# A change to a kernel

A Trainium2 kernel in Tile for eight cores. Each change is traced through the code before it is run; then its result is given, and at the end why.

## The inputs

From the reference program:

~~~python
kernel_name = 'mk_adj_preln_d1_adj_r2_febfc6'
_drawn_inputs = setup_float32
def setup_float32(seed: int=0):
    np.random.seed(seed)
    _w = jnp.asarray
    def _rec_inputs():
        import jax
        import jax.numpy as jnp
        _gk = jax.random.key(0)
        x = -0.0005207 + 1.001 * jax.random.normal(jax.random.fold_in(_gk, 1), (4096, 128), jnp.float32)
        _w = (1.0 + jnp.arange(4096, dtype=jnp.float32)) ** (-0.5)
        _w = _w / _w.mean()
        _pij = jnp.clip(0.000976562 * _w[:, None] * _w[None, :], 0.0, 1.0)
        _a = jax.random.uniform(jax.random.fold_in(_gk, 2), (4096, 4096)) < _pij
        _a = jnp.logical_or(_a, jnp.eye(4096, dtype=bool))
        _af = _a.astype(jnp.float32)
        adj = _af
        return (x, adj)
    x, adj = _rec_inputs()
    def _L0_gnn_setup():
        import jax, jax.numpy as jnp
        import numpy as np
        EPS = 1e-08
        NEG = -10000000000.0
        def _l2norm(v):
            n = jnp.sqrt(jnp.sum(v * v, axis=-1, keepdims=True))
            return v / jnp.maximum(n, EPS)
        key = jax.random.key(0)
        k1, k2, k3 = jax.random.split(key, 3)
        N, M, D = (4096, 4096, 128)
        x = jax.random.normal(k1, (N, D), dtype=jnp.float32)
        y = jax.random.normal(k2, (M, D), dtype=jnp.float32)
        adj = (jax.random.uniform(k3, (N, M)) < 0.02).astype(jnp.float32)
        adj = adj.at[jnp.arange(N), jnp.arange(N) % M].set(1.0)
        return {'x': x, 'y': y, 'adj': adj}
    _L0_gnn_all = _L0_gnn_setup()
    _L0_gnn_in = {k: v for k, v in _L0_gnn_all.items() if k in ('y',)}
    del _L0_gnn_all
    return {'x': x, 'adj': adj, 'L0_gnn_y': _L0_gnn_in['y']}
def setup_float32(seed=0):
    import zlib
    import numpy as np
    out = dict(_drawn_inputs(seed))
    spreads = {}
    factors = {}
    for name, (base, spread) in spreads.items():
        noise = np.random.default_rng([zlib.crc32(name.encode()), seed]).standard_normal(out[name].shape)
        drawn = base * np.exp(spread * noise) if base else spread * noise
        out[name] = jnp.asarray(drawn.astype(out[name].dtype))
    for name, factor in factors.items():
        out[name] = (out[name] * factor).astype(out[name].dtype)
    return out
def setup_inputs():
    return {k: jnp.asarray(v).astype(jnp.bfloat16) for k, v in setup_float32(0).items()}
~~~

## The kernel

This version passes the check below.

~~~python
import math
from concourse import mybir
from concourse.libnrt import PhysicalAddress, get_dma_mask_from_physical, logical_to_physical_core_id
from concourse.masks import make_identity
BF = mybir.dt.bfloat16
F32 = mybir.dt.float32
ALU = mybir.AluOpType
ACTF = mybir.ActivationFunctionType
N, D, R = 4096, 128, 8
Q = N // R
J = Q // 128
T = N // 128
NY = 4
TY = T // NY
LC = NY - 1
TA = 4
GROUPS = (((0, 2), (2, 2), (4, 4)), ((0, 2), (2, 2), (4, 4)))
LAST = TY
HALF = LAST // 2
STEPS = T - LAST + 2 * HALF
NA = (T - LAST) // TA
TINY = 2.0 ** -60
def input_shard_spec():
    return {
        "x": (("core_a", "core_b", "hbm"), None),
        "adj": (("core_a", "core_b", "hbm"), None),
    }
def kernel(tc, ins, outs):
    nc = tc.nc
    with (
        tc.sbuf_pool(name="const", bufs=1) as cp,
        tc.sbuf_pool(name="work", bufs=10) as wp,
        tc.psum_pool(name="ps_acc", bufs=1) as pacc,
        tc.psum_pool(name="ps_s", bufs=3) as pss,
        tc.psum_pool(name="ps_m", bufs=2) as psm,
    ):
        with tc.manual_schedule():
            body(tc, nc, ins["x"], ins["adj"], ins["L0_gnn_y"], outs[0], cp, wp, pacc, pss, psm)
def body(tc, nc, x, adj, y, out, cp, wp, pacc, pss, psm):
    x_sb = cp.tile([128, J, D], BF, name="x_sb")
    kT0 = cp.tile([128, 1, TY * 128], BF, name="kT0")
    kT12 = cp.tile([128, 1, 2 * TY * 128], BF, name="kT12")
    kT = [kT0, kT12[:, :, 0:TY * 128], kT12[:, :, TY * 128:]]
    adjT = [cp.tile([128, TA, Q], BF, name=f"adjT{c}") for c in range(NA)]
    adjH = [cp.tile([128, LAST, 256], BF, name=f"adjH{h}") for h in range(2)]
    yb = [cp.tile([128, TY, D + 1], BF, name=f"yb{c}") for c in range(NY)]
    nc.sync.dma_start(out=x_sb[:].rearrange("p (h i) d -> p h i d", h=2),
                      in_=x[:, :].rearrange("(h p i) d -> p h i d", h=2, p=128))
    def load_keys(c):
        nc.sync.dma_start_transpose(out=kT[c][:], in_=y[c * TY * 128:(c + 1) * TY * 128, :])
    def load_mask(a):
        nc.sync.dma_start_transpose(out=adjT[a][:], in_=adj[:, a * TA * 128:(a + 1) * TA * 128])
    def load_rows(g):
        k, n = LC * TY + g * h0, h0
        nc.sync.dma_start(out=yb[LC][:, g * n:g * n + n, 0:D], in_=y[k * 128:(k + n) * 128, :].rearrange("(u p) d -> p u d", p=128))
    h0 = TY // 2
    nc.vector.memset(yb[LC][:, :, D:D + 1], 2.0)
    load_keys(0)
    nc.sync.dma_start_transpose(out=kT12[:], in_=y[TY * 128:LC * TY * 128, :])
    load_mask(0)
    load_mask(1)
    load_rows(0)
    load_mask(2)
    load_rows(1)
    for a in range(3, NA):
        load_mask(a)
    for h in range(2):
        nc.sync.dma_start_transpose(out=adjH[h][:], in_=adj[h * 256:h * 256 + 256, NA * TA * 128:])
    nc.scalar.preload_act_table_set("natural_log_exp_and_others")
    zeros = cp.tile([128, Q], BF, name="zeros")
    nc.vector.memset(zeros[:], 0.0)
    every = [[cp.tile([128, n, 2, D], BF, name=f"every{h}{k}") for k, (_, n) in enumerate(GROUPS[h])] for h in range(2)]
    mine = [e[0][:, 0] for e in every]
    for e in every[0]:
        nc.vector.memset(e[:], 0.0)
    ident = cp.tile([128, 128], BF, name="ident")
    make_identity(nc, ident[:])
    ones = cp.tile([128, 1], BF, name="ones")
    nc.gpsimd.memset(ones[:], 1.0)
    mean_w = cp.tile([128, 128], BF, name="mean_w")
    nc.gpsimd.memset(mean_w[:], TINY / N)
    fall = cp.tile([128, D + 1], BF, name="fall")
    nc.gpsimd.memset(fall[:, D:D + 1], 2.0 * TINY)
    ln_half = cp.tile([128, 1], F32, name="ln_half")
    nc.gpsimd.memset(ln_half[:], -math.log(2.0))
    half = cp.tile([128, TY], F32, name="half")
    nc.gpsimd.memset(half[:], -0.5)
    for c in range(LC):
        nc.gpsimd.memset(yb[c][:, :, D:D + 1], 2.0)
    for e in every[1]:
        nc.gpsimd.memset(e[:], 0.0)
    st = cp.tile([128, J, 6], F32, name="st")
    mv = cp.tile([128, J, 2], F32, name="mv")
    veps = cp.tile([128, J], F32, name="veps")
    vs = cp.tile([128, J], F32, name="vs")
    ss = cp.tile([128, J], F32, name="ss")
    lnq = cp.tile([128, J], F32, name="lnq")
    rq = cp.tile([128, J], F32, name="rq")
    rstd = cp.tile([128, J], F32, name="rstd")
    cc = cp.tile([128, J, D], BF, name="cc")
    cs = cp.tile([128, J, D], BF, name="cs")
    qn = cp.tile([128, J, D], BF, name="qn")
    qT = cp.tile([128, 2, 128, 2], BF, name="qT")
    sq = [cp.tile([128, TY * 128], BF, name=f"sq{c}") for c in range(LC)]
    kn = cp.tile([128, TY, D], BF, name="kn")
    knT = cp.tile([128, TY, 128], BF, name="knT")
    ssn = cp.tile([128, TY], F32, name="ssn")
    lnk = cp.tile([128, 2 * TY], F32, name="lnk")
    sqn = cp.tile([128, TY, D], BF, name="sqn")
    misc = pacc.tile([128, 512], F32, name="misc")
    ssk, ymb = misc[:, 0:T], misc[:, 128:128 + D]
    kn_ps = misc[:, 256:512].bitcast(BF).rearrange("p (u k) -> p u k", k=128)
    ssm = cp.tile([128, T], F32, name="ssm")
    rk = cp.tile([128, T], F32, name="rk")
    banks = [pacc.tile([128, 512], F32, name=f"acc{h}") for h in range(2)]
    accA, accB = (b[:, 0:2 * (D + 1)].rearrange("p (i d) -> p i d", i=2) for b in banks)
    acc = [accA[:, 0], accA[:, 1], accB[:, 0], accB[:, 1]]
    base = cp.tile([128, J, D], F32, name="base")
    ysum = cp.tile([128, TA, D], F32, name="ysum")
    ysv = cp.tile([128, TA, D], BF, name="ysv")
    ysumb = cp.tile([128, TA, D], BF, name="ysumb")
    z = cp.tile([128, J], F32, name="z")
    zd = cp.tile([128, J, 128], BF, name="zd")
    r = cp.tile([128, J], F32, name="r")
    yps, ss_, es, ps_ = {}, {}, {}, {}
    done, ahead, exped = 0, 3, 0
    def warm(n):
        w = pss.tile([128, Q], F32, name="s_ps", tag="s")
        for _ in range(n):
            nc.tensor.matmul(w[:], zeros[:, 0:128], zeros[:], start=True, stop=True)
    def square(c, eng, lo=0, hi=TY):
        s = slice(lo * 128, hi * 128)
        eng.tensor_mul(sq[c][:, s], kT[c][:, 0, s], kT[c][:, 0, s])
    def key_sums(c, lo=0, hi=TY):
        for u in range(lo, hi):
            t = c * TY + u
            nc.tensor.matmul(ssk[:, t:t + 1], sq[c][:, u * 128:(u + 1) * 128], ones[:], start=True, stop=True)
    def key_floor(c, lo=0, hi=TY):
        s = slice(c * TY + lo, c * TY + hi)
        nc.vector.tensor_scalar(ssm[:, s], ssn[:, lo:hi] if c == LC else ssk[:, s], 1e-16, None, ALU.max)
    def key_norms(c, lo=0, hi=TY):
        s = slice(c * TY + lo, c * TY + hi)
        key_floor(c, lo, hi)
        nc.gpsimd.tensor_tensor(rk[:, s], ssm[:, s], half[:, 0:hi - lo], ALU.pow)
    def late_norms(lo, hi):
        nonlocal exped
        nc.scalar.activation(lnk[:, 0:hi - lo], ssm[:, lo:hi], ACTF.Ln)
        exped += 1
        exps(exped)
        nc.scalar.activation(rk[:, lo:hi], lnk[:, 0:hi - lo], ACTF.Exp, scale=-0.5)
    def y_transpose(c, lo=0, hi=TY):
        if lo == 0:
            yps[c] = psm.tile([128, TY, 128], BF, name="yps", tag="m")
        for u in range(lo, hi):
            nc.tensor.transpose(yps[c][:, u, :], kT[c][:, 0, u * 128:(u + 1) * 128], ident[:])
    def y_evac(c, lo=0, hi=TY):
        nc.vector.tensor_copy(yb[c][:, lo:hi, 0:D], yps[c][:, lo:hi, :])
    def y_half(c, i):
        return yb[c][:, i * TA:(i + 1) * TA, 0:D]
    def sum_y(c, i):
        nc.gpsimd.tensor_add(ysum[:], ysum[:], y_half(c, i))
    def row_sums(u):
        v = yb[LC][:, u, 0:D]
        nc.vector.scalar_tensor_tensor(sqn[:, u], v, 1.0, v, ALU.mult, ALU.mult, accum_out=ssn[:, u:u + 1])
    def scale_rows(g):
        u = slice(g * h0, g * h0 + h0)
        nc.gpsimd.tensor_mul(kn[:, u], yb[LC][:, u, 0:D], rk[:, LC * TY:][:, u].unsqueeze(2).broadcast_to([128, h0, D]))
    def row_transpose(g):
        for u in range(h0):
            nc.tensor.transpose(kn_ps[:, u], kn[:, g * h0 + u, :], ident[:])
    def row_evac(g):
        nc.vector.tensor_copy(knT[:, g * h0:g * h0 + h0], kn_ps)
    warm(8)
    square(0, nc.gpsimd, 0, h0)
    def query_norm(h):
        c = slice(2 * h, 2 * h + 2)
        nc.vector.tensor_max(ss[:, c], ss[:, c], vs[:, c])
        nc.scalar.activation(lnq[:, c], ss[:, c], ACTF.Ln, scale=65536.0)
    def query_scale(h):
        c = slice(2 * h, 2 * h + 2)
        nc.scalar.activation(rq[:, c], lnq[:, c], ACTF.Exp, scale=-0.5)
    for h in range(2):
        for j in (2 * h, 2 * h + 1):
            nc.vector.bn_stats(st[:, j, :], x_sb[:, j, :])
        for j in (2 * h, 2 * h + 1):
            nc.vector.bn_aggr(mv[:, j, :], st[:, j, :])
        for j in (2 * h, 2 * h + 1):
            nc.vector.tensor_scalar(cc[:, j, :], x_sb[:, j, :], mv[:, j, 0:1], 0.0, ALU.subtract, ALU.max)
            if j < 3:
                nc.scalar.activation(cs[:, j, :], cc[:, j, :], ACTF.Square, accum_out=ss[:, j:j + 1])
        if h:
            query_norm(0)
        nc.vector.tensor_scalar(vs[:, 2 * h:2 * h + 2], mv[:, 2 * h:2 * h + 2, 1], 1e-5, 1e-16, ALU.add, ALU.mult)
    query_scale(0)
    nc.vector.scalar_tensor_tensor(cs[:, 3, :], cc[:, 3, :], 1.0, cc[:, 3, :], ALU.mult, ALU.mult, accum_out=ss[:, 3:4])
    y_transpose(0, 0, 6)
    key_sums(0, 0, h0)
    query_norm(1)
    query_scale(1)
    y_transpose(0, 6, TY)
    qps = [pss.tile([128, 2 * J, 128], BF, name="qps", tag="s") for _ in range(3)]
    key_norms(0, 0, h0)
    for j in range(J):
        nc.vector.tensor_scalar(qn[:, j, :], cc[:, j, :], rq[:, j:j + 1], None, ALU.mult)
        if j == 1:
            nc.vector.tensor_scalar_add(veps[:], mv[:, :, 1], 1e-5)
    for j in range(J):
        if j == 2:
            y_transpose(1, 0, 2)
        nc.tensor.transpose(qps[max(0, j - 1)][:, int(j == 1), :], qn[:, j, :], ident[:])
    y_transpose(1, 2, 4)
    nc.scalar.copy(yb[0][:, 0:2, 0:D], yps[0][:, 0:2, :])
    nc.scalar.activation(qT[:, 0].rearrange("d p i -> d i p"), qps[0][:, 0:2], ACTF.Copy, scale=256.0)
    for i in range(2):
        nc.vector.tensor_scalar(qT[:, 1, :, i], qps[1 + i][:, 0], 256.0, None, ALU.mult)
    square(0, nc.vector, h0, TY)
    square(1, nc.gpsimd, 0, h0)
    nc.scalar.activation(rstd[:], veps[:], ACTF.Ln)
    nc.scalar.activation(rstd[:], rstd[:], ACTF.Exp, scale=-0.5, bias=ln_half[:])
    qTf = qT[:].rearrange("d h p i -> d (h p i)")
    def unit(t):
        v = t - (T - LAST)
        return v // HALF, T - LAST + 2 * (v % HALF)
    def scores(t):
        pool, tag = (psm, "m") if t >= 6 and (t - 6) % 5 in (0, 4) else (pss, "s")
        s_ps = pool.tile([128, Q], F32, name="s_ps", tag=tag)
        if t < T - LAST:
            u = t % TY
            nc.tensor.matmul(s_ps[:], kT[t // TY][:, 0, u * 128:(u + 1) * 128], qTf, start=True, stop=True)
        else:
            h, k = unit(t)
            for m in range(2):
                nc.tensor.matmul(s_ps[:, m * 256:m * 256 + 256], knT[:, k % TY + m], qTf[:, h * 256:h * 256 + 256], start=True, stop=True)
        ss_[t] = s_ps
    def exps(t):
        es[t] = wp.tile([128, Q], BF, name="e")
        ps_[t] = wp.tile([128, 2, 128, 2], BF, name="p")
        nc.scalar.activation(es[t][:], ss_[t][:], ACTF.Exp, scale=rk[:, t:t + 1] if t < T - LAST else 1.0)
    def mask(t):
        p = ps_[t][:].rearrange("k m p i -> k m (p i)")
        if t < T - LAST:
            a = adjT[t // TA][:, t % TA].rearrange("k (m q) -> k m q", m=2)
        else:
            h, k = unit(t)
            a = adjH[h][:, k - T + LAST:k - T + LAST + 2]
        nc.vector.tensor_mul(p, es[t][:].rearrange("k (m q) -> k m q", m=2), a)
    def pv(t):
        order = [(m, i) for i in range(2) for m in range(2)] if t >= T - LAST else [(m, i) for m in range(2) for i in range(2)]
        for m, i in order:
            h, k = (m, t) if t < T - LAST else unit(t)
            if t >= T - LAST:
                k += m
            nc.tensor.matmul(acc[2 * h + i], ps_[t][:, m, :, i], yb[k // TY][:, k % TY, :],
                             start=(t == 0 and i == 0), stop=(k == T - 1), skip_group_check=True)
    def residual(j):
        nc.vector.scalar_tensor_tensor(base[:, j, :], cc[:, j, :], rstd[:, j:j + 1], x_sb[:, j, :], ALU.mult, ALU.add)
    def empty_rows():
        for h, a in enumerate((accA, accB)):
            nc.vector.tensor_scalar(z[:, 2 * h:2 * h + 2], a[:, :, D], 1e-6, None, ALU.is_lt)
    def recip(j):
        nc.vector.reciprocal(r[:, j:j + 1], acc[j][:, D:D + 1])
    def finish(j):
        nc.vector.scalar_tensor_tensor(mine[j // 2][:, j % 2], acc[j][:, 0:D], r[:, j:j + 1], base[:, j, :], ALU.mult, ALU.add)
    es[0] = wp.tile([128, Q], BF, name="e")
    ps_[0] = wp.tile([128, 2, 128, 2], BF, name="p")
    s0 = [pss.tile([128, Q], F32, name="s_ps", tag="s") for _ in range(2)]
    for h in range(2):
        nc.tensor.matmul(s0[h][:, 0:256], kT[0][:, 0, 0:128], qTf[:, h * 256:h * 256 + 256], start=True, stop=True)
        nc.scalar.activation(es[0][:, h * 256:h * 256 + 256], s0[h][:, 0:256], ACTF.Exp, scale=rk[:, 0:1])
        if not h:
            y_transpose(1, 4, TY)
    scores(1)
    key_sums(0, h0, TY)
    scores(2)
    scores(3)
    y_evac(0, 2, TY)
    key_norms(0, h0, TY)
    y_transpose(2)
    y_evac(1, 0, h0)
    square(2, nc.gpsimd, 0, h0)
    def lead(t):
        nonlocal ahead, exped
        while ahead < min(STEPS - 1, t + (4 if t in (0, 4, 5) or 24 < t < 27 else 3 if t < 4 else 5 if t < 25 else 3)):
            ahead += 1
            scores(ahead)
        while exped < min(STEPS - 1, t + 1):
            exped += 1
            exps(exped)
    for t in range(STEPS - HALF):
        lead(t)
        mask(t)
        if t == 0:
            square(1, nc.vector, h0, TY)
        if t == 1:
            y_evac(1, h0, TY)
        if t in (2, 3):
            y_evac(2, (t - 2) * h0, (t - 1) * h0)
        for u in {5: (0,), 6: (1,), 7: (2,), 8: (3,), 9: (4,), 10: (5, 6), 11: (7,)}.get(t, ()):
            row_sums(u)
        if t == 8:
            key_norms(2)
            key_floor(LC, 0, h0)
            sum_y(1, 0)
        if t == 12:
            key_floor(LC, h0, TY)
        if t == 14:
            late_norms(LC * TY, T)
            scale_rows(0)
            scale_rows(1)
            sum_y(1, 1)
            sum_y(LC, 1)
        if t in (17, 19):
            row_transpose((t - 17) // 2)
        if t in (18, 20):
            row_evac((t - 18) // 2)
        if t == 14:
            nc.vector.tensor_add(ysv[:], y_half(2, 0), y_half(2, 1))
        if t == 17:
            nc.vector.tensor_add(ysv[:], ysv[:], y_half(LC, 0))
        if t == 18:
            nc.gpsimd.tensor_add(ysumb[:], ysum[:], ysv[:])
            nc.gpsimd.tensor_mul(zd[:], ident[:].unsqueeze(1).broadcast_to([128, J, 128]), z[:].unsqueeze(2).broadcast_to([128, J, 128]))
        while done < t - (1 if t < 4 or t > 7 else 2) + 1:
            pv(done)
            done += 1
            if done == 15:
                empty_rows()
        if t == 1:
            key_sums(1)
            key_norms(1)
            square(2, nc.gpsimd, h0, TY)
            nc.gpsimd.tensor_add(ysum[:], y_half(0, 0), y_half(0, 1))
        if t == 7:
            key_sums(2)
        if t in (7, 20, 21, 22):
            residual(max(t - 19, 0))
        if t == 23:
            for u in range(TA):
                nc.tensor.matmul(ymb, mean_w[:], ysumb[:, u], start=(u == 0), stop=(u == TA - 1))
        if t == 25:
            nc.vector.tensor_copy(fall[:, 0:D], ymb)
    def fallback(j):
        nc.tensor.matmul(acc[j], zd[:, j, :], fall[:], start=False, stop=False, skip_group_check=True)
    o = out[:, :].rearrange("(r h p i) d -> h p r i d", p=128, h=2, i=2)
    with tc.collective(replica_groups=[list(range(R))], shared_outs=[e[:, int(not k):] for ev in every for k, e in enumerate(ev)], sems=sum(map(len, GROUPS)),
                       alternate_barrier_sems=True) as cc_:
        fallback(0)
        fallback(1)
        pv(STEPS - HALF - 1)
        for t in range(STEPS - HALF, STEPS):
            lead(t)
            mask(t)
            if t == STEPS - HALF:
                fallback(2)
                fallback(3)
            if t == STEPS - HALF + 1:
                nc.vector.reciprocal(r[:, 0:2], accA[:, :, D])
            if t == STEPS - HALF + 2:
                finish(0)
            if t == STEPS - 1:
                finish(1)
            pv(t)
        recip(2)
        recip(3)
        finish(2)
        finish(3)
        for arm in tc.SwitchCoreId([mybir.EngineType.Pool, mybir.EngineType.SP], n=256):
            rank = arm.logical % R
            chip = [logical_to_physical_core_id(arm.logical - rank + i, arm.node_id_4, trn_type="TRN2") for i in range(R)]
            masks = [get_dma_mask_from_physical(p, chip[0]) for p in chip]
            sems = iter(cc_.sems)
            pieces = [(every[h][k], *g, next(sems)) for h in range(2) for k, g in enumerate(GROUPS[h])]
            if rank:
                to = PhysicalAddress.from_phys(chip[0])
                for h in range(2):
                    for e, first, n, sem in pieces[h * len(GROUPS[0]):][:len(GROUPS[h])]:
                        if first <= rank < first + n:
                            for i in range(2):
                                cc_.remote_dma(e[:, rank - first, i], mine[h][:, i], remote_sem=sem, pid=to.pnc, routing_id=to.rid,
                                               dma_engine_mask=masks[rank])
            else:
                cc_.wait_entry_barrier(synchronizes=[e[:, int(not first):] for e, first, *_ in pieces])
                for e, first, n, sem in pieces:
                    lo = int(not first)
                    cc_.wait_inc(sem, 2 * sum(m.bit_count() for m in masks[first + lo:first + n]), acquire=[e[:, lo:]])
                for h in range(2):
                    for e, first, n, sem in pieces[h * len(GROUPS[0]):][:len(GROUPS[h])]:
                        nc.sync.dma_start(out=o[h][:, first:first + n], in_=e[:])
~~~

## The check

Each version is built for the chip and then run in the instruction-level simulator with its race detector on. The run must end, and the outputs must be finite and agree with the reference within bounds. A version can fail by a data race, a semaphore race, a deadlock, NaN or inf, wrong values, a read of memory that it has not written, or a refusal by the build. The simulator fills memory that was never written with NaN and refuses most reads of bytes that still belong to an earlier tile. Tile gives a tile its slot at its first write; tiles of one tag take their slots in the order in which the code first writes them, while other ready work may be reordered; a deadlock over slots is found when the kernel is built. The race detector takes semaphore waits and drains, with what follows from them, as order. Queue order serves between TensorE's matmuls and transposes, except in the row-tile case below; on another engine it does not order a compute instruction's write after an earlier compute instruction's read, whatever the distance. It also counts as data races, when nothing orders them, two engines on one PSUM bank and 32-partition quadrant, reads included; two matmuls from different row tiles of one tiling mode into one bank and quadrant; and two Pool instructions in which different Q7 cores both read or both write the same 16 partitions, the cores being counted from each operand's start partition. A wait on an engine's compute instruction covers its earlier compute instructions. Most reads of SBUF or PSUM bytes last written under another tensor's name are refused, padding included.

## Change 1, to the kernel above

~~~diff
--- before.py
+++ after.py
@@ -309,10 +309,10 @@
             scale_rows(1)
             sum_y(1, 1)
             sum_y(LC, 1)
-        if t in (17, 19):
-            row_transpose((t - 17) // 2)
         if t in (18, 20):
-            row_evac((t - 18) // 2)
+            row_transpose((t - 18) // 2)
+        if t in (19, 21):
+            row_evac((t - 19) // 2)
         if t == 14:
             nc.vector.tensor_add(ysv[:], y_half(2, 0), y_half(2, 1))
         if t == 17:
~~~

### Trace

1. The diff has one hunk, in the `for t in range(STEPS - HALF)` loop. `row_transpose(g)` moves from t = 17, 19 to t = 18, 20. `row_evac(g)` moves from t = 18, 20 to t = 19, 21. The buffers touched are `kn` and `ident` (read), `kn_ps` (columns 256:512 of PSUM tile `misc`) and `knT` (written). No pool tag, semaphore or shape is altered.

2. Constants: T = 32, TY = 8, LAST = 8, HALF = 4, STEPS = 24 + 8 = 32, h0 = 4. The loop runs t = 0 to 27. `row_transpose(0)` writes `kn_ps[:, 0..3]` and `row_evac(0)` copies them to `knT[:, 0:4]`; g = 1 fills `knT[:, 4:8]`.

3. Is `kn` ready at t = 18? `scale_rows(0)` and `scale_rows(1)` are both issued at t = 14 and write all of `kn` on GpSimd. The transposes at t = 18 and 20 come later in the code, so Tile orders them behind those writes. This place is closed by the line `scale_rows(1)`.

4. Is `kn_ps` reused too early? The new order is transpose(0) at 18, evac(0) at 19, transpose(1) at 20, evac(1) at 21. Each half is read before the next one overwrites it, and Tile makes the transpose wait for the copy. The other users of `misc` are `ssk` and `ymb`. `key_sums(2)` at t = 7 is read by `key_norms(2)` at t = 8, long before. `ymb` is first written at t = 23, after evac(1) at 21. The Trainium skill's PSUM page says a 1- or 2-byte transpose clears the bank's has_written bits, and no accumulation group is open in `misc` at t = 18 to 21, so nothing is lost.

5. Who reads `knT`? Only `scores(t)` for t >= 24: `nc.tensor.matmul(s_ps[:, ...], knT[:, k % TY + m], ...)`. By `unit(t)`: t = 24 gives k = 24, blocks 0 and 1; t = 25 blocks 2 and 3; t = 26 blocks 4 and 5; t = 27 blocks 6 and 7; 28 to 31 repeat them for h = 1.

6. When are those issued? `lead(t)` is the first line of each trip and raises `ahead` to `min(31, t + d)`. For t = 0, d is 4; for t = 6 to 24, d is 5; for 25 and 26 it is 4. At t = 18 the target is 23, so `scores(23)` is the last, and it still uses `kT[2]`. At t = 19 the target is 24, so `scores(24)` is issued inside `lead(19)`, reading `knT[:, 0]` and `knT[:, 1]`. At t = 20 it is `scores(25)`, at t = 21 `scores(26)`.

7. Does the evacuation precede that read? Before the change `row_evac(0)` stood at t = 18, ahead of `lead(19)`. Now it stands in trip 19, after `lead(19)` and `mask(19)`. The call `knT = cp.tile(...)` writes nothing, and no memset touches `knT`. So in traced order `scores(24)` reads `knT[:, 0:2]` before any instruction writes any part of that tile.

8. Could Tile repair the order? Dependencies follow the order of tracing: a read is tied to earlier writes, and a later write is made to wait for the read. Here the copy would be placed behind the matmul as a write after a read, so the matmul cannot receive the new data. Its slot is also not yet given, since that comes with the first write. The read is therefore of unwritten memory on every schedule.

9. The remaining reads: `scores(25)` in `lead(20)` takes blocks 2 and 3, written at t = 19, which is in order. `scores(26)` in `lead(21)` takes blocks 4 and 5, but `row_evac(1)` now comes later in trip 21, so the same fault occurs a second time. `scores(27)` in `lead(22)` is in order.

10. Weighing: the `kn_ps` handover and `misc` sharing hold. The certain fault is the stationary operand `knT[:, 0]` of `scores(24)`, read one trip too early. Any NaN in `e` or the output would be a consequence of that read, which is met first. A complaint by the build over a tile read without a first write is conceivable, but the printed lines do not show one. The forecast is a read of memory never written.

Verdict before the run: it reads memory that it has not written, or goes out of bounds (chance of passing: 2 in 100).

### Result

The version read memory that it had not written, or went out of bounds.

~~~text
concourse.bass_interp.WorkerFailure: Worker process crashed during simulation: 1 (exit code 1), 2 (exit code 1), 3 (exit code 1), 4 (exit code 1), 5 (exit code 1), 6 (exit code 1), 7 (exit code 1), 8 (exit code 1)
Worker 1 raised RuntimeError: Attempt to read data for sbuf tensor knT_189 (id: 50) accessed memory that's uninitialized
(The other workers' errors are in this exception's `raised`, and on stderr.)
~~~

## Trying a fix

Step 7 found this fault: knT_189 in the message of Worker 1 is `knT`, which `scores(24)` reads inside `lead(19)` before `row_evac(0)`. Step 9 gives the same slip for `row_evac(1)` and `lead(21)`. A repair must put each copy ahead of its trip's `lead(t)`.

~~~diff
--- before.py
+++ after.py
@@ -288,4 +288,6 @@
             exps(exped)
     for t in range(STEPS - HALF):
+        if t in (19, 21):
+            row_evac((t - 19) // 2)
         lead(t)
         mask(t)
@@ -312,6 +314,4 @@
         if t in (18, 20):
             row_transpose((t - 18) // 2)
-        if t in (19, 21):
-            row_evac((t - 19) // 2)
         if t == 14:
             nc.vector.tensor_add(ysv[:], y_half(2, 0), y_half(2, 1))
~~~

Blocks 0 to 3 of `knT` are now written before `lead(19)` and blocks 4 to 7 before `lead(21)`, so `scores(24)` to `scores(27)` find written data. The transposes stay one trip ahead, at 18 and 20, and each half of `kn_ps` is copied before reuse. No tile, slot or semaphore is added. The copy on VectorE waits only for earlier transposes, so no cycle arises. A hidden second fault is unlikely. Chance of passing: 95 in 100.

The patched version passed the check.

The pass confirms that the simulator accepts both copies placed ahead of `lead(19)` and `lead(21)`; the patched version was not run on a chip. The patch cures the fault and keeps trips 19 and 21, but gives up the copies' place behind `mask(t)` on VectorE. "A repair must put each copy ahead of its trip's `lead(t)`" is too strong: a copy after the transposes in trips 18 and 20, or a shorter lookahead, also orders them. "Each half of `kn_ps` is copied before reuse" is loose: `kn_ps` holds the four blocks of one group, and `row_evac(g)` copies all of it before the next group's transposes overwrite it; the halves are those of `kn` and `knT`.

## Why change 1 failed

The rule comes from the code's order and the check's ban on unwritten reads: Tile makes a later copy wait for an earlier read and cannot let it feed that read. Before the change, `row_evac` in trips 18 and 20 stood one trip ahead of its first reader.

A chip would be harmed (not run): the matmuls would take leftover SBUF bytes as keys and give wrong scores for key blocks 24, 25, 28 and 29 in the half h = 0.

The trace in hindsight. The forecast was right. Steps 6 and 7 decided it, and they hold.

The result settles step 10's doubt: the build accepted the kernel and the simulator refused the read.

The second fault of step 9 follows from the code but was not reached in the failing run. The patched version does not have it, because `row_evac(1)` now stands ahead of `lead(21)`.

To carry over. When a producer is moved by a trip in a loop whose consumer is issued ahead, compute the consumer's lookahead for that trip and check whether the consumer call stands before or after the producer inside the same trip.
